# A change to a kernel

A Trainium2 kernel in raw Bass. Each change is traced through the code before it is run; then its result is given, and at the end why.

## The inputs

From the reference program:

~~~python
kernel_name = 'mk_perceiver_d1_seqx_r8_d3f6a2'
~~~

The reference program's inputs, by name, type and shape:

~~~text
x: float32 [1, 128, 512]
ctx_4096: float32 [1, 2048, 512]
mask_BxSxS2_ff0: float32 [1, 128, 2048]
L0_xattn_wq: float32 [512, 4096]
L0_xattn_wk: float32 [512, 1024]
L0_xattn_wv: float32 [512, 1024]
L0_xattn_wo: float32 [4096, 512]
L0_attn_in_proj_w: float32 [18560, 512]
L0_attn_conv_w: float32 [10240, 1, 4]
L0_attn_conv_b: float32 [10240]
L0_attn_dt_bias: float32 [128]
L0_attn_A_log: float32 [128]
L0_attn_D: float32 [128]
L0_attn_norm_weight: float32 [8192]
L0_attn_out_proj_w: float32 [512, 8192]
L0_ffn_weight_quantized: int32 [131072]
L0_ffn_weight_scales: float32 [512, 32]
L0_ffn_weight_zero_points: int32 [512, 32]
L0_ffn_bias: float32 [512]
~~~

## The kernel

This version passes the check below. Parts that the changes do not touch are left out, as marked.

~~~python
from contextlib import ExitStack
import numpy as np
import concourse.bass as bass
from concourse import mybir
F32 = mybir.dt.float32
F32R = mybir.dt.float32r
I32 = mybir.dt.int32
ALU = mybir.AluOpType
ACT = mybir.ActivationFunctionType
X_AXIS = mybir.AxisListType.X
P = 128
DM = 512
KC = DM // P
# ... lines 14 to 16 left out
G = 8
HG = 4
DH = 128
INTER = 8192
CH = INTER // 512
HC = 8
PH = 64
# ... lines 24 to 26 left out
BCC = 4
XT_TILES = INTER // P + 4 * BCC
NG = 8
QG = 32
PAIRS = (slice(0, KC // 2), slice(KC // 2, KC))
HALVES = (slice(0, DM // 2), slice(DM // 2, DM))
# ... lines 33 to 36 left out
def at_least(eng, sem, count):
    if not isinstance(count, int) or count > 0:
        eng.wait_ge(sem, count)
def keep_wait_apart(eng):
    eng.nop(nofuse=True)
def build(nc, x, mask, ctx_t, rope_k_cos, rope_k_sin, rope_q_cos, rope_q_sin, wk, wv, wq, wo, w_dt, w_bc,
          w_hs, w_gate, w_out, conv_w, conv_b, dt_bias, a_log, d_skip, norm_w, q_packed, q_scale, q_zero,
          q_bias, out):
    with ExitStack() as whole:
        def sb(name, shape, dt=F32, scope=whole):
            return scope.enter_context(nc.sbuf_tensor(name, shape, dt))
        xres = sb("xres", [P, DM])
        for_q = ExitStack()
        qx_lo = sb("qx_lo", [P, KC, P], F32R, for_q)
        qx_hi = sb("qx_hi", [P, KC, P], F32R, for_q)
        for_q.close()
        xn = sb("xn", [P, DM])
        bias_bc = sb("bias_bc", [P, DM])
# ... lines 55 to 64 left out
        attn = ExitStack()
        ctx_hi = sb("ctx_hi", [P, KC, SK], F32R, attn)
        ctx_lo = sb("ctx_lo", [P, KC, SK], F32R, attn)
        k_hi = sb("k_hi", [P, SK], F32R, attn)
# ... lines 69 to 76 left out
        third = ExitStack()
# ... lines 78 to 81 left out
        third.close()
        diagonal = ExitStack()
        diag_hi = sb("diag_hi", [P, HG, P], F32R, diagonal)
        diagonal.close()
# ... lines 86 to 92 left out
        arriving = ExitStack()
        wk_raw = sb("wk_raw", [P, KC, DH], F32, arriving)
        wv_raw = sb("wv_raw", [P, KC, DH], F32, arriving)
        wqo_raw = sb("wqo_raw", [P, KC, 512], F32, arriving)
        arriving.close()
# ... lines 98 to 108 left out
        stage = ExitStack()
        ctx_raw = sb("ctx_raw", [P, KB, KC, 512], F32, stage)
        stage.close()
        output = ExitStack()
        sb("probs_of_three", [P, HG - 1, SK], F32, output)
        attn_hi = sb("attn_hi", [P, HG, P], F32R, output)
        attn_lo = sb("attn_lo", [P, HG, P], F32R, output)
        output.close()
        turned = ExitStack()
        probs_r = sb("probs_r", [P, HG, SK], F32R, turned)
        diag_lo = probs_r[:, :, 0:P]
        turned.close()
        probs = sb("probs", [P, HG, SK], F32, attn)
        attn.close()
# ... lines 123 to 131 stand in the diff
        cw = sb("cw", [P, XT_TILES, TAPS], F32, mam)
        cb = sb("cb", [P, XT_TILES], F32, mam)
        nw = sb("nw", [P, INTER // P], F32, mam)
        d_bc = sb("d_bc", [P, MH], F32, mam)
        dtb_bc = sb("dtb_bc", [P, MH], F32, mam)
        alog_bc = sb("alog_bc", [P, MH], F32, mam)
# ... lines 138 to 156 stand in the diff
        a_dt = sb("a_dt", [P, MH], F32, mam)
        x_dt = sb("x_dt", [P, 2, HC, PH], F32, mam)
        x_skip = sb("x_skip", [P, 2, 512], F32, mam)
        gate = sb("gate", [P, 2, 512], F32, mam)
# ... lines 161 to 167 stand in the diff
        ms = sb("ms", [P, 1], F32, mam)
        ms_eps = sb("ms_eps", [P, 1], F32, mam)
        group_scale = sb("group_scale", [P, 1], F32, mam)
        mam.close()
        bank = [whole.enter_context(nc.psum_tensor(f"bank{i}", [P, 512], F32)) for i in range(8)]
        ring_a = bank[0:4]
        ring_b = bank[4:6]
        pv_bank, oq_bank = bank[6], bank[7]
        inv_sum, inv_lo = oq_bank[:, 0:HG], oq_bank[:, HG:2 * HG]
        dt_bank = bank[1]
        bc_bank = [bank[0], bank[2], bank[3], bank[4]]
# ... lines 179 to 186 stand in the diff
            attn_hi_ready attn_lo_ready ctx_hi_ready ctx_lo_ready wk_hi_ready wk_lo_ready wv_hi_ready wv_lo_ready
            kproj_ready krope_mul krope_add k_hi_ready k_lo_ready qproj_ready qrope_mul qrope_add qT_mm qT_hi_ready
            qT_lo_ready vproj_ready v_copied vT_mm v_hi_ready v_lo_ready scores_ready scores_masked neg_max_ready
            probs_ready pT_mm pt_hi_ready pt_lo_ready pv_ready inv_sum_ready inv_hi_ready inv_lo_ready diag_ready
            bcast_mm bcast_ready attn_out_ready oproj_ready res_added small_in dequant_in dt_in gate_in0 gate_in1
            hs_in0 hs_in1 wout_in0 wout_in1 dt_mm dt_step dt_act neg_a a_dt_ready bc_mm bc_tap bc_tap_added bc_conv
# ... lines 193 to 199 stand in the diff
        first_ctx_in = [whole.enter_context(nc.semaphore(f"first_ctx_in{i}")) for i in range(2)]
        ctx_in = [whole.enter_context(nc.semaphore(f"ctx_in{b}")) for b in range(KB)]
        rope_k_in = [whole.enter_context(nc.semaphore(f"rope_k_in{b}")) for b in range(KB)]
        gate_in, hs_in, wout_in, decay_in = ([s[f"{n}{i}"] for i in range(2)]
                                             for n in ("gate_in", "hs_in", "wout_in", "decay_in"))
        block = whole.enter_context(nc.Block())
        @block.sync
        def _(sp):
# ... lines 208 to 215 left out
            for i, two in enumerate(PAIRS):
# ... lines 217 to 235 left out
            with sp.Fori(2, G) as g:
# ... lines 237 to 244 left out
            sp.wait_ge(s["qproj_ready"], G)
            sp.dma_start(wqo_raw[:, :, :], wo[G - 2]).then_inc(s["wo_in"], 16)
            sp.wait_ge(s["oproj_ready"], G - 1)
            sp.dma_start(wqo_raw[:, :, :], wo[G - 1]).then_inc(s["wo_in"], 16)
            def load_decay(c, slot):
                sp.dma_start(decay[:, slot, :, :].rearrange("p h l -> p (h l)"),
                             decay_rows[c, :].partition_broadcast(P)).then_inc(decay_in[slot], 16)
            sp.wait_ge(s["vproj_ready"], KB * G)
            for i in range(BCC):
                ring, sem = (w_gate_sb, gate_in) if i < 2 else (w_out_sb, wout_in)
# ... lines 255 to 261 left out
            sp.dma_start(w_hs_sb[:, 0, :, :], w_hs[0]).then_inc(hs_in[0], 16)
            sp.dma_start(w_hs_sb[:, 1, :, :], w_hs[1]).then_inc(hs_in[1], 16)
# ... lines 264 to 267 left out
            for i in range(2):
                sp.wait_ge(s["bc_mm"], i + 1)
                sp.dma_start(w_gate_sb[:, i, :, :], w_gate[i]).then_inc(gate_in[i], 16)
            sp.wait_ge(s["step_decay_ready"], 1)
            sp.dma_start(decay_rows.rearrange("c (h l) -> (c h) l", h=HC), step_decay[:, :])\
                .then_inc(s["decay_rows_stored"], 16)
            sp.wait_ge(s["decay_rows_stored"], 16)
            for i in range(2):
                load_decay(i, i)
# ... lines 277 to 306 stand in the diff
            sp.wait_ge(s["out_stored"], 32)
        @block.tensor
        def _(pe):
            def pairs(dst, left_hi, left_lo, right_hi, right_lo, first, last):
                pe.matmul(dst, left_hi, right_hi, start=first, stop=False)
                pe.matmul(dst, left_hi, right_lo, start=False, stop=False)
                return pe.matmul(dst, left_lo, right_hi, start=False, stop=last)
            def transpose_norm(n):
# ... lines 315 to 318 left out
            def first_head(g):
                return isinstance(g, int) and g == 0
# ... lines 321 to 332 left out
            def project_q(g):
                if first_head(g):
                    pe.wait_ge(s["qx_lo_ready"], 1)
                for c in range(KC):
                    if first_head(g) and c == 0:
                        pe.wait_ge(s["first_wq_lo"], 1)
                    elif c == (2 if first_head(g) else 0):
# ... lines 340 to 394 left out
            def transpose_probs(g, t, last_head):
# ... lines 396 to 398 left out
                elif t >= 2:
# ... lines 400 to 406 left out
            def attend(g, last_head):
                for t in range(KT + 2):
# ... lines 409 to 414 left out
                    if t == sum_steps(last_head)[2]:
                        if first_head(g) or not isinstance(g, int):
# ... lines 417 to 452 left out
            with pe.Fori(0, G - 1) as g:
# ... lines 454 to 461 left out
            scores(G - 1)
            attend(G - 1, True)
            pe.wait_ge(s["wo_lo_ready"], G)
            for dst, cols in zip((oq_bank, bank[0]), HALVES):
                for h in range(HG):
                    pe.wait_ge(s["attn_lo_ready"], G + h // 2)
                    last = pairs(dst[:, 0:DM // 2], attn_hi[:, h, :], attn_lo[:, h, :], wqo_hi[:, h, cols],
# ... lines 469 to 476 left out
            def project_transposed(dst, w, done):
                for t in range(4):
                    for c in range(KC):
                        last = pe.matmul(dst[:, t * P:(t + 1) * P], w[:, c, t * P:(t + 1) * P], xnT[:, c, :],
                                         start=c == 0, stop=c == KC - 1)
                last.then_inc(done, 1)
            for i in range(BCC):
                ring, sem = (w_gate_sb, gate_in) if i < 2 else (w_out_sb, wout_in)
                pe.wait_ge(sem[i % 2], 16)
                project_transposed(bc_bank[i], ring[:, i % 2, :, :], s["bc_mm"])
                if i == 1:
                    pe.wait_ge(s["a_dt_ready"], 1)
# ... lines 489 to 502 stand in the diff
                    at_least(pe, s["out_added"], n)
                if isinstance(n, int) and n == CH // 2 - 1:
                    for dst, cols in zip((bank[6], bank[0]), HALVES):
                        for t in range(4):
                            pe.wait_ge(s["ygT_lo_ready"], 4 * (2 * n + i) + t + 1)
                            last = pairs(dst[:, 0:DM // 2], y_gT_hi[:, t, :], y_gT_lo[:, t, :], w_out_hi[:, i, t, cols],
                                         w_out_lo[:, i, t, cols], i == 0 and t == 0, i == 1 and t == 3)
                        if i == 1:
                            last.then_inc(s["out_half_mm"], 1)
                    if i == 0:
                        last.then_inc(s["out_mm"], 1)
                    return
                for t in range(4):
                    last = pairs(bank[6][:, :], y_gT_hi[:, t, :], y_gT_lo[:, t, :], w_out_hi[:, i, t, :],
                                 w_out_lo[:, i, t, :], i == 0 and t == 0, i == 1 and t == 3)
                last.then_inc(s["out_mm"], 1)
            def transpose_hs(n, i):
                c = 2 * n + i
                pe.wait_ge(s["hs_act"], c + 1)
                at_least(pe, s["x_ready"], c)
                for t in range(4):
                    last = pe.transpose(bank[3][:, t * P:(t + 1) * P], hsT[:, i, t, :], ident[:, :])
                last.then_inc(s["hsT_mm"], 1)
            def chunk_step(n, i, first, last_chunk):
                c = 2 * n + i
                if not last_chunk and not (isinstance(n, int) and n == 0):
                    hs_step(n + i, 1 - i)
                if not first:
                    transpose_hs(n, i)
                if first:
                    pe.wait_ge(s["xnT_lo_ready"], 1)
# ... lines 534 to 540 stand in the diff
                                 w_gate_lo[:, i, k, :], k == 0, k == KC - 1)
                last.then_inc(s["gate_mm"], 1)
                if first:
# ... lines 544 to 560 stand in the diff
                last.then_inc(s["ygT_mm"], 1)
            pe.wait_ge(s["bc_tap"], 4)
            pe.wait_ge(s["bc_conv"], 4)
            hs_step(0, 0)
            pe.wait_ge(s["step_decay_ready"], 1)
# ... lines 566 to 572 stand in the diff
            chunk_step(0, 1, False, False)
            with pe.Fori(1, CH // 2 - 1) as n:
                chunk_step(n, 0, False, False)
                chunk_step(n, 1, False, False)
            chunk_step(CH // 2 - 1, 0, False, False)
            chunk_step(CH // 2 - 1, 1, False, True)
            out_step(CH // 2 - 1, 1)
            def transpose_weights(c):
                for o in range(KC):
                    last = pe.transpose(bank[1 + c][:, o * P:(o + 1) * P], weights[:, o, c * P:(c + 1) * P],
# ... lines 583 to 589 left out
            for dst, cols in zip((bank[5], bank[0]), HALVES):
                for c in range(KC):
                    pe.wait_ge(s["wT_ready"], c + 1)
                    last = pe.matmul(dst[:, 0:DM // 2], xnT[:, c, :], wT[:, c, cols], start=c == 0, stop=c == KC - 1)
                last.then_inc(s["ffn_mm"], 1)
        @block.scalar
        def _(act):
# ... lines 597 to 631 left out
            def v_rest(g):
                for b in range(KB - 1):
                    v_high(g, b)
                    if b == 0 and not (isinstance(g, int) and g == 0):
# ... lines 636 to 667 left out
            ctx_high(0, PAIRS[0])
# ... lines 669 to 672 left out
            ctx_high(0, PAIRS[1])
            act.wait_ge(s["wq_in"], 16)
            for two, done in zip(PAIRS, (s["first_wq_hi"], s["wq_hi_ready"])):
                act.activation(wqo_hi[:, two, :], wqo_raw[:, two, :], ACT.Copy).then_inc(done, 1)
            act.wait_ge(ctx_in[1], 16)
            ctx_high(1, PAIRS[0])
            ctx_high(1, PAIRS[1])
# ... lines 680 to 691 left out
            with act.Fori(0, G - 1) as g:
# ... lines 693 to 699 left out
            v_high(G - 1, KB - 1)
            wo_high(G - 1)
            exps(G - 1, True)
            pt_high(G - 1, True)
            for i in range(2):
                act.wait_ge(s["attn_out_ready"], G + i)
# ... lines 706 to 718 left out
            for i in range(BCC):
                act.wait_ge(s["bc_mm"], i + 1)
                for t in range(4):
                    tile = 4 * i + t
                    act.activation(bc_acc[:, tile, :], bc_bank[i][:, t * P:(t + 1) * P], ACT.Identity,
# ... lines 724 to 728 left out
                if i == 2:
                    act.wait_ge(gate_in[0], 32)
                    act.activation(w_gate_hi[:, :, :], w_gate_sb[:, 0, :, :], ACT.Copy)\
                        .then_inc(s["gate_hi_ready"], 1)
            def bc_silu(i):
                act.wait_ge(s["bc_conv"], 4 * (i + 1))
                act.activation(bc_act[:, 4 * i:4 * i + 4, :].rearrange("p t l -> p (t l)"),
                               bc_acc[:, 4 * i:4 * i + 4, :].rearrange("p t l -> p (t l)"), ACT.Silu)\
                    .then_inc(s["bc_act_ready"], 1)
            def gate_high(n, i):
                act.wait_ge(gate_in[i], 16 * n + 32)
# ... lines 740 to 746 stand in the diff
                c = 2 * n + i
                act.wait_ge(s["hs_mm"], c + 1)
# ... lines 749 to 755 stand in the diff
            def silu_step(n, i):
                c = 2 * n + i
                act.wait_ge(s["hs_conv"], 12 * (c + 1))
                if not (isinstance(n, int) and n == 0):
                    act.wait_ge(s["hsT_mm"], c - 1)
                act.activation(hsT[:, i, :, :].rearrange("p t l -> p (t l)"),
# ... lines 762 to 770 stand in the diff
                act.activation(gate[:, i, :], bank[2][:, :], ACT.Silu).then_inc(s["gate_act"], 1)
                if not last_chunk:
                    gate_high(n + i, 1 - i)
                    silu_step(n + i, 1 - i)
                act.wait_ge(s["y_gated"], c + 1)
                if i == 0:
                    at_least(act, s["ms_sum"], n)
                if not (isinstance(n, int) and n == 0 and i == 0):
# ... lines 779 to 781 left out
                act.wait_ge(s["ygT_mm"], c + 1)
                at_least(act, s["out_mm"], c)
                for t in range(4):
                    act.activation(y_gT_hi[:, t, :], ygT_bank(t, last_chunk)[:, t * P:(t + 1) * P], ACT.Identity,
                                   scale=nw[:, bass.ds(4 * c + t, 1)]).then_inc(s["ygT_hi_ready"], 1)
# ... lines 787 to 794 left out
            with act.Fori(1, CH // 2 - 1) as n:
                chunk_act(n, 0, False)
                chunk_act(n, 1, False)
            chunk_act(CH // 2 - 1, 0, False)
            chunk_act(CH // 2 - 1, 1, True)
            for c in range(KC):
                act.wait_ge(s["wT_mm"], c + 1)
                act.activation(wT[:, c, :], bank[1 + c][:, :], ACT.Copy).then_inc(s["wT_ready"], 1)
# ... lines 803 to 806 left out
        def _(dve):
# ... lines 808 to 811 left out
            def layer_norm(n):
# ... lines 813 to 815 left out
                dve.tensor_scalar(xn[:, :], xres[:, :], mean_var[:, 0:1], rstd[:, 0:1], ALU.subtract, ALU.mult)\
                    .then_inc(s["xn_ready"], 1)
            def k_rotate(g, b):
                blk, slot = slice(b * 512, (b + 1) * 512), (b + 1) % 2
                dve.wait_ge(s["kproj_ready"], KB * g + b + 1)
                if b == 0 and not (isinstance(g, int) and g == 0):
# ... lines 822 to 827 left out
                dve.tensor_tensor(rope_a[:, slot, :], ring_a[b][:, :], cos_k[:, blk], ALU.mult)
                dve.tensor_tensor(rope_b[0:64, slot, :], ring_a[b][64:128, :], sin_k[64:128, blk], ALU.mult)
                dve.tensor_tensor(rope_b[64:128, slot, :], ring_a[b][0:64, :], sin_k[0:64, blk], ALU.mult)\
# ... lines 831 to 834 left out
            def q_rotate(g):
# ... lines 836 to 840 left out
                dve.tensor_tensor(rope_a[:, 0, :].rearrange("p (h d) -> p h d", d=DH // 2),
                                  oq_bank[:, :].rearrange("p (h d) -> p h d", d=DH // 2), cos, ALU.mult)
                dve.scalar_tensor_tensor(qb[:, :, 0, :], q[:, :, 1, :], -1.0, sin, ALU.mult, ALU.mult)
                dve.tensor_tensor(qb[:, :, 1, :], q[:, :, 0, :], sin, ALU.mult).then_inc(s["qrope_mul"], 1)
# ... lines 845 to 847 left out
            def q_low(g):
                dve.wait_ge(s["qT_hi_ready"], g + 1)
                dve.tensor_tensor(qT_lo[:, :, :].rearrange("p h t -> p (h t)"), ring_b[0][:, :],
                                  qT_hi[:, :, :].rearrange("p h t -> p (h t)").bitcast(F32), ALU.subtract)\
# ... lines 852 to 859 left out
            def v_low(g, b):
                dve.wait_ge(s["v_hi_ready"], KB * g + b + 1)
                dve.tensor_tensor(v_lo[:, 4 * b:4 * b + 4, :].rearrange("p t d -> p (t d)"), ring_b[b % 2][:, :],
                                  v_hi[:, 4 * b:4 * b + 4, :].rearrange("p t d -> p (t d)").bitcast(F32),
                                  ALU.subtract).then_inc(s["v_lo_ready"], 1)
# ... lines 865 to 883 left out
            def inverse_sums(g, last_head):
# ... lines 885 to 892 left out
                dve.tensor_scalar(inv_hi[:, :], inv_sum, 1.0, None, ALU.mult).then_inc(s["inv_hi_ready"], 1)
                dve.wait_ge(s["inv_hi_ready"], g + 1)
                dve.tensor_tensor(inv_lo, inv_sum, inv_hi[:, :].bitcast(F32), ALU.subtract)\
                    .then_inc(s["inv_lo_ready"], 1)
                dve.wait_ge(s["k_lo_ready"], KB * (g + (1 if last_head else 2)))
                dve.tensor_tensor(diag_hi[:, :, :], ident[:, :].unsqueeze(1).broadcast_to([P, HG, P]),
                                  inv_sum.unsqueeze(2).broadcast_to([P, HG, P]), ALU.mult)
            def inverse_sums_low(g):
                dve.wait_ge(s["inv_lo_ready"], g + 1)
                dve.wait_ge(s["pT_mm"], KT * g + 1)
                dve.tensor_tensor(diag_lo, ident[:, :].unsqueeze(1).broadcast_to([P, HG, P]),
                                  inv_lo.unsqueeze(2).broadcast_to([P, HG, P]), ALU.mult)\
                    .then_inc(s["diag_ready"], 1)
            def pt_low(g, last_head):
                for t in range(KT):
                    dve.wait_ge(s["pt_hi_ready"], KT * g + t + 1)
                    dve.tensor_tensor(pt_lo[t % 3], ring_b[(t + 1) % 2][:, :], pt_hi[t % 3].bitcast(F32), ALU.subtract)\
# ... lines 910 to 914 left out
            def scale_out(g):
                dve.wait_ge(s["bcast_ready"], g + 1)
                dve.wait_ge(s["pv_ready"], g + 1)
                dve.tensor_tensor(probs[:, 1, 0:512], pv_bank[:, :], probs[:, 2, 0:512], ALU.mult)\
# ... lines 919 to 923 left out
            def attn_low(g):
                dve.wait_ge(s["attn_hi_ready"], g + 1)
                dve.tensor_tensor(attn_lo[:, :, :].rearrange("p h t -> p (h t)"), probs[:, 1, 0:512],
                                  attn_hi[:, :, :].rearrange("p h t -> p (h t)").bitcast(F32), ALU.subtract)\
# ... lines 928 to 932 left out
            def ctx_low(b, i, pieces=slice(0, KC)):
                dve.wait_ge(s["ctx_hi_ready"], i)
                dve.tensor_tensor(ctx_lo[:, pieces, b * 512:(b + 1) * 512], ctx_raw[:, b, pieces, :],
                                  ctx_hi[:, pieces, b * 512:(b + 1) * 512].bitcast(F32), ALU.subtract)\
# ... lines 937 to 940 left out
            ctx_low(0, 1, PAIRS[0])
            dve.wait_ge(s["qx_hi_ready"], 1)
            dve.tensor_tensor(qx_lo[:, :, :].rearrange("p c t -> p (c t)"), oq_bank[:, :],
                              qx_hi[:, :, :].rearrange("p c t -> p (c t)").bitcast(F32), ALU.subtract)\
                .then_inc(s["qx_lo_ready"], 1)
            ctx_low(0, 2, PAIRS[1])
            for two, high, low in zip(PAIRS, ("first_wq_hi", "wq_hi_ready"), ("first_wq_lo", "wq_lo_ready")):
                dve.wait_ge(s[high], 1)
                dve.tensor_tensor(wqo_lo[:, two, :], wqo_raw[:, two, :], wqo_hi[:, two, :].bitcast(F32), ALU.subtract)\
                    .then_inc(s[low], 1)
            ctx_low(1, 3, PAIRS[0])
            ctx_low(1, 4, PAIRS[1])
# ... lines 953 to 963 left out
            with dve.Fori(0, G - 1) as g:
# ... lines 965 to 973 left out
            mask_scores(G - 1)
            pt_low(G - 1, True)
            dve.wait_ge(s["bcast_ready"], G)
            dve.wait_ge(s["pv_ready"], G)
            for i in range(2):
                two = slice(256 * i, 256 * (i + 1))
                dve.tensor_tensor(probs[:, 1, two], pv_bank[:, two], probs[:, 2, two], ALU.mult)\
                    .then_inc(s["attn_out_ready"], 1)
            for i in range(2):
                two = slice(2 * i, 2 * i + 2)
                dve.wait_ge(s["attn_hi_ready"], G + i)
                dve.tensor_tensor(attn_lo[:, two, :].rearrange("p h t -> p (h t)"), probs[:, 1, 256 * i:256 * (i + 1)],
                                  attn_hi[:, two, :].rearrange("p h t -> p (h t)").bitcast(F32), ALU.subtract)\
                    .then_inc(s["attn_lo_ready"], 1)
            for half, src in enumerate((oq_bank, bank[0])):
                cols = HALVES[half]
                dve.wait_ge(s["o_half_mm"], half + 1)
                dve.tensor_tensor(xres[:, cols], xres[:, cols], src[:, 0:DM // 2], ALU.add)\
                    .then_inc(s["xres_half_added"], 1)
                half_stats(2, half)
            def digits_of_weights():
                dve.wait_ge(s["dequant_in"], 48)
                dve.tensor_scalar(digits[:, :, :, 0], packed[:, :, :], 15, None, ALU.bitwise_and)\
                    .then_inc(s["digits_ready"], 1)
                dve.tensor_scalar(digits[:, :, :, 1], packed[:, :, :], 4, None, ALU.arith_shift_right)\
                    .then_inc(s["digits_ready"], 1)
            def subtract_zeros(rows):
                dve.wait_ge(s["digits_ready"], 2)
                for o in rows:
                    dve.tensor_tensor(weights[:, o, :].rearrange("p (g k) -> p g k", g=QG),
                                      digits[:, o, :, :].rearrange("p (g k) two -> p g (k two)", g=QG),
                                      zero_sb[:, o, :].unsqueeze(2).broadcast_to([P, QG, DM // QG]), ALU.subtract)\
# ... lines 1006 to 1013 left out
            dve.scalar_tensor_tensor(dt_t[:, 0, :], dt_x[:, :], -1.0, dt_x[:, :], ALU.mult, ALU.min)\
                .then_inc(s["dt_step"], 1)
            dve.wait_ge(s["xnT_hi_ready"], 1)
            dve.tensor_tensor(xnT_lo[:, :, :], xnT[:, :, :], xnT_hi[:, :, :].bitcast(F32), ALU.subtract)\
# ... lines 1018 to 1028 left out
            dve.tensor_tensor(dt_t[:, 2, :], dt_t[:, 2, :], dt[:, :], ALU.mult).then_inc(s["dt_step"], 1)
# ... lines 1030 to 1032 left out
            dve.tensor_tensor(dt_t[:, 2, :], dt_t[:, 2, :], dt_t[:, 1, :], ALU.mult).then_inc(s["dt_step"], 1)
# ... lines 1034 to 1038 left out
            dve.scalar_tensor_tensor(a_dt[:, :], dt[:, :], -1.0, alog_bc[:, :], ALU.mult, ALU.mult)\
# ... lines 1040 to 1042 left out
            def bc_taps(i):
                dve.wait_ge(s["bc_tap"], 4 * (i + 1))
                for k in range(1, TAPS):
                    if k > 1:
                        dve.wait_ge(s["bc_tap_added"], 4 * (2 * i + k - 1))
                    for t in range(4):
                        tile = 4 * i + t
                        dve.scalar_tensor_tensor(
                            bc_acc[:, tile, k:], bc_bank[i][:, t * P:t * P + P - k],
                            cw[:, INTER // P + tile, TAPS - 1 - k:TAPS - k], bc_acc[:, tile, k:], ALU.mult, ALU.add)\
                            .then_inc(s["bc_tap_added" if k < TAPS - 1 else "bc_conv"], 1)
            def scan_decay(n, i):
                dve.wait_ge(decay_in[i], 16 * n + 16)
                for j in range(2):
# ... lines 1057 to 1069 stand in the diff
                dve.wait_ge(s["digits_off"], KC)
                for o in range(KC):
                    last = dve.tensor_tensor(weights[:, o, :].rearrange("p (g k) -> p g k", g=QG),
# ... lines 1073 to 1083 stand in the diff
                    if last_chunk or t == 0:
                        dve.wait_ge(s["ygT_hi_ready"], 4 * c + (2 * (t // 2 + 1) if last_chunk else 4))
                    dve.scalar_tensor_tensor(y_gT_lo[:, t, :], ygT_bank(t, last_chunk)[:, t * P:(t + 1) * P],
                                             nw[:, bass.ds(4 * c + t, 1)], y_gT_hi[:, t, :].bitcast(F32),
                                             ALU.mult, ALU.subtract).then_inc(s["ygT_lo_ready"], 1)
            def conv_step(n, i):
                c = 2 * n + i
                dve.wait_ge(s["hs_tap"], 4 * (c + 1))
                for k in range(1, TAPS):
                    if k > 1:
# ... lines 1094 to 1100 stand in the diff
                dve.wait_ge(s["scale_ready"], n + 1)
                dve.scalar_tensor_tensor(xres[:, :], bank[6][:, :], group_scale[:, 0:1], xres[:, :], ALU.mult, ALU.add)\
                    .then_inc(s["out_added"], 1)
# ... lines 1104 to 1110 stand in the diff
                hs = bank[3][:, :].rearrange("p (h d) -> p h d", h=HC)
                dve.tensor_tensor(x_dt[:, i, :, :], hs, dt[:, bass.ds(HC * c, HC)].unsqueeze(2)
                                  .broadcast_to([P, HC, PH]), ALU.mult)
                dve.tensor_tensor(x_skip[:, i, :].rearrange("p (h d) -> p h d", h=HC), hs,
# ... lines 1115 to 1127 stand in the diff
                dve.wait_ge(s["x_ready"], c + 1)
                dve.tensor_tensor(bank[4][:, :], bank[4][:, :], x_skip[:, i, :], ALU.add).then_inc(s["y_sum"], 1)
                dve.wait_ge(s["y_sum"], c + 1)
                dve.wait_ge(s["gate_act"], c + 1)
                if not first_group:
                    dve.wait_ge(s["ygT_mm"], c - 1)
# ... lines 1134 to 1143 stand in the diff
            conv_step(0, 0)
# ... lines 1145 to 1150 stand in the diff
                chunk_dve(n, 0, False, False)
                chunk_dve(n, 1, False, False)
            chunk_dve(CH // 2 - 1, 0, False, False)
            chunk_dve(CH // 2 - 1, 1, False, True)
            dve.wait_ge(s["scale_ready"], CH // 2)
            for half, src in enumerate((bank[6], bank[0])):
                cols = HALVES[half]
                dve.wait_ge(s["out_half_mm"], half + 1)
                dve.scalar_tensor_tensor(xres[:, cols], src[:, 0:DM // 2], group_scale[:, 0:1], xres[:, cols],
                                         ALU.mult, ALU.add).then_inc(s["xres_half_added"], 1)
# ... lines 1161 to 1166 left out
            for half, src in enumerate((bank[5], bank[0])):
                cols = HALVES[half]
                dve.wait_ge(s["ffn_mm"], half + 1)
                dve.tensor_tensor(xres[:, cols], xres[:, cols], src[:, 0:DM // 2], ALU.add)\
                    .then_inc(s["ffn_added"], 1)
        @block.gpsimd
        def _(pool):
# ... lines 1174 to 1178 left out
            def split_weight(raw, hi, lo, arrived, hi_done, lo_done, g):
# ... lines 1180 to 1183 left out
                pool.tensor_tensor(lo[:, :, :], raw[:, :, :], hi[:, :, :].bitcast(F32), ALU.subtract)\
                    .then_inc(lo_done, 1)
            def k_low(g):
                for b in range(KB):
                    blk = slice(b * 512, (b + 1) * 512)
                    pool.wait_ge(s["k_hi_ready"], KB * g + b + 1)
                    pool.tensor_tensor(k_lo[:, blk], rope_a[:, (b + 1) % 2, :], k_hi[:, blk].bitcast(F32),
                                       ALU.subtract)\
# ... lines 1192 to 1196 left out
            def wqo_low(hi_ready, done, g):
                pool.wait_ge(hi_ready, g + 1)
                pool.tensor_tensor(wqo_lo[:, :, :], wqo_raw[:, :, :], wqo_hi[:, :, :].bitcast(F32), ALU.subtract)\
# ... lines 1200 to 1212 left out
            with pool.Fori(1, G) as g:
                split_wk(g)
                wqo_low(s["wq_hi_ready"], s["wq_lo_ready"], g)
                split_wv(g)
                k_low(g)
                wqo_low(s["wo_hi_ready"], s["wo_lo_ready"], g - 1)
            wqo_low(s["wo_hi_ready"], s["wo_lo_ready"], G - 1)
            norm_scale(2)
            def out_low(n, i):
# ... lines 1222 to 1241 stand in the diff
                pool.wait_ge(s["ms_sum"], n + 1)
                keep_wait_apart(pool)
                pool.tensor_scalar(ms_eps[:, :], ms[:, :], NG / INTER, EPS, ALU.mult, ALU.add)\
                    .then_inc(s["ms_eps_ready"], 1)
                pool.wait_ge(s["ms_eps_ready"], n + 1)
                at_least(pool, s["out_added"], n)
                pool.tensor_tensor(group_scale[:, :], ms_eps[:, :], half_neg[:, :], ALU.pow)\
                    .then_inc(s["scale_ready"], 1)
            pool.wait_ge(s["gate_hi_ready"], 1)
# ... lines 1251 to 1271 stand in the diff
def _rope_tables():
    freq = _F(1.0) / _F(10000.0) ** (np.arange(0, DH, 2, dtype=_F) / _F(DH))
    angle = np.arange(SK, dtype=_F)[:, None] * freq[None, :].astype(_F)
    cos, sin = np.cos(angle.astype(np.float64)), np.sin(angle.astype(np.float64))
    k_cos = np.concatenate([cos.T, cos.T]).astype(_F)
    k_sin = np.concatenate([sin.T, -sin.T]).astype(_F)
    q_scale = 1.0 / np.sqrt(float(DH))
    return k_cos, k_sin, (cos[:P] * q_scale).astype(_F), (sin[:P] * q_scale).astype(_F)
def kernel(**inputs):
# ... lines 1281 to 1286 left out
    gate_end, hs_end, bc_end = INTER, 2 * INTER, 2 * INTER + 2 * G * NS
    k_cos, k_sin, q_cos, q_sin = _rope_tables()
    laid = {
# ... lines 1290 to 1296 left out
        "wo": a["L0_xattn_wo"].reshape(G, HG, DH, DM).transpose(0, 2, 1, 3),
# ... lines 1298 to 1300 left out
        "w_gate": by_input(w_in[:, :gate_end], 512),
        "w_out": a["L0_attn_out_proj_w"].T.reshape(CH, 4, P, DM).transpose(0, 2, 1, 3),
# ... lines 1303 to 1308 left out
        "q_packed": a["L0_ffn_weight_quantized"].reshape(KC, P, DM // 2).transpose(1, 0, 2),
# ... lines 1310 to 1318 left out
    args.append(nc.dram_tensor("out_x", (P, DM), F32, kind="ExternalOutput").ap())
    build(nc, *args)
    r = run_bass_kernel_spmd(nc, [arrays], core_ids=[0])
    return r.results[0]["out_x"].reshape(1, P, DM)
~~~

## The check

Each version is built for the chip and then run in the instruction-level simulator with its race detector on. The run must end, and the outputs must be finite and agree with the reference within bounds. A version can fail by a data race, a semaphore race, a deadlock, NaN or inf, wrong values, a read of memory that it has not written, or a refusal by the build. The simulator fills memory that was never written with NaN and refuses most reads of bytes that still belong to an earlier tile.

## Change 1, to the kernel above

~~~diff
--- before.py
+++ after.py
@@ -123,9 +123,9 @@
         mam = ExitStack()
         arriving = ExitStack()
         w_gate_sb = sb("w_gate_sb", [P, 2, KC, 512], F32, arriving)
-        w_out_sb = sb("w_out_sb", [P, 2, KC, 512], F32, arriving)
         arriving.close()
         w_gate_lo = sb("w_gate_lo", [P, 2, KC, 512], F32R, mam)
+        w_out_sb = sb("w_out_sb", [P, 2, KC, 512], F32, mam)
         w_out_lo = sb("w_out_lo", [P, 2, KC, 512], F32R, mam)
         w_hs_sb = sb("w_hs_sb", [P, 2, KC, 512], F32, mam)
         w_dt_sb = sb("w_dt_sb", [P, KC, MH], F32, mam)
@@ -138,19 +138,22 @@
         scale_sb = sb("scale_sb", [P, KC, QG], F32, mam)
         zero_sb = sb("zero_sb", [P, KC, QG], I32, mam)
         packed = sb("packed", [P, KC, DM // 2], I32, mam)
-        digits = sb("digits", [P, KC, DM // 2, 2], I32, mam)
+        early = ExitStack()
+        digits = sb("digits", [P, KC, DM // 2, 2], I32, early)
+        early.close()
+        wT = sb("wT", [P, KC, DM], F32, mam)
         weights = sb("weights", [P, KC, DM], F32, mam)
-        wT = sb("wT", [P, KC, DM], F32, mam)
         decay = sb("decay", [P, 2, HC, P], F32, mam)
         step_decay = sb("step_decay", [P, P], F32, mam)
         squares = sb("squares", [P, 512], F32, mam)
-        bc_acc = sb("bc_acc", [P, 4 * BCC, P], F32, mam)
-        bc_act = sb("bc_act", [P, 4 * BCC, P], F32, mam)
         w_gate_hi = sb("w_gate_hi", [P, KC, 512], F32R, mam)
+        pre = ExitStack()
+        bc_acc = sb("bc_acc", [P, 4 * BCC, P], F32, pre)
+        bc_act = sb("bc_act", [P, 4 * BCC, P], F32, pre)
+        pre.close()
         w_out_hi = sb("w_out_hi", [P, 2, KC, 512], F32R, mam)
         xnT_hi = sb("xnT_hi", [P, KC, P], F32R, mam)
         xnT_lo = sb("xnT_lo", [P, KC, P], F32R, mam)
-        gm = sb("gm", [P, G, P], F32, mam)
         dt_x = sb("dt_x", [P, MH], F32, mam)
         dt_t = sb("dt_t", [P, 4, MH], F32, mam)
         dt = sb("dt", [P, MH], F32, mam)
@@ -161,7 +164,6 @@
         y = sb("y", [P, 2, 512], F32, mam)
         conv = sb("conv", [P, 2, 4, P], F32, mam)
         hsT = sb("hsT", [P, 2, 4, P], F32, mam)
-        m_t = sb("m_t", [P, 2, HC, P], F32, mam)
         y_gT_hi = sb("y_gT_hi", [P, 4, P], F32R, mam)
         y_gT_lo = sb("y_gT_lo", [P, 4, P], F32R, mam)
         square_sum = sb("square_sum", [P, 2], F32, mam)
@@ -179,8 +181,11 @@
         last_step_bank = bank[1][:, MH:MH + P]
         same_step_bank = bank[7]
         decay_rows = nc.dram_tensor("decay_rows", (CH, HC * P), F32).ap()
+        gm_bank = [bank[1], bank[5]]
         def ygT_bank(t, last_chunk):
-            return bank[3] if last_chunk and t >= 2 else bank[5]
+            return bank[3] if last_chunk and t >= 2 else bank[4]
+        def hs_bank(n, i):
+            return bank[6] if isinstance(n, int) and n == 0 and i == 1 else bank[0]
         names = """consts_ready ones_r_ready x_in mask_in tables_in bias_in wk_in wv_in
             wq_in wo_in out_stored xres_half_added norm_stats norm_agg norm_eps norm_rstd xn_ready xnT_mm xnT_ready
             qx_hi_ready qx_lo_ready first_wq_hi first_wq_lo wq_hi_ready wq_lo_ready wo_hi_ready wo_lo_ready
@@ -193,7 +198,7 @@
             bc_act_ready aT_mm step_decay_ready decay_rows_stored decay_in0 decay_in1 same_step_ready scan_ready g_mm gm_ready
             digits_ready digits_off weights_ready wT_mm wT_ready hs_mm hs_tap hs_conv hs_act hsT_mm x_ready m_ready
             gate_mm gate_act y_mm y_sum y_gated square_ready xnT_hi_ready xnT_lo_ready gate_hi_ready gate_lo_ready
-            first_gate_lo gate_lo_half wout_hi_ready wout_lo_ready last_wout_lo ygT_mm ygT_hi_ready ygT_lo_ready out_mm ms_sum
+            first_gate_lo wout_hi_ready wout_lo_ready ygT_mm ygT_hi_ready ygT_lo_ready out_mm ms_sum
             ms_eps_ready scale_ready out_added ffn_mm ffn_bias ffn_added o_half_mm out_half_mm last_exp
             last_sum_ready""".split()
         s = {n: whole.enter_context(nc.semaphore(n)) for n in names}
@@ -277,30 +282,24 @@
             for i in range(2):
                 sp.wait_ge(s["bc_mm"], i + 3)
                 sp.dma_start(w_out_sb[:, i, :, :], w_out[i]).then_inc(wout_in[i], 16)
-            def refill(n, i, hs, gate, out_w):
+            def refill(n, i, hs):
                 c = 2 * n + i
                 if hs:
                     sp.wait_ge(s["hs_mm"], c + 2)
                     sp.dma_start(w_hs_sb[:, 1 - i, :, :], w_hs[c + 3]).then_inc(hs_in[1 - i], 16)
-                if gate:
-                    sp.wait_ge(s["m_ready"], c + 1)
-                    load_decay(c + 2, i)
-                if gate:
-                    sp.wait_ge(s["gate_mm"], c + 1)
-                    sp.dma_start(w_gate_sb[:, i, :, :], w_gate[c + 2]).then_inc(gate_in[i], 16)
-                if out_w:
-                    sp.wait_ge(s["out_mm"], c)
-                    sp.dma_start(w_out_sb[:, 1 - i, :, :], w_out[c + 1]).then_inc(wout_in[1 - i], 16)
+                sp.wait_ge(s["gate_mm"], c + 1)
+                sp.dma_start(w_gate_sb[:, i, :, :], w_gate[c + 2]).then_inc(gate_in[i], 16)
+                sp.wait_ge(s["wout_lo_ready"], c + 1)
+                sp.dma_start(w_out_sb[:, i, :, :], w_out[c + 2]).then_inc(wout_in[i], 16)
+                sp.wait_ge(s["y_mm"], c + 1)
+                load_decay(c + 2, i)
             sp.wait_ge(s["hs_mm"], 1)
             sp.dma_start(w_hs_sb[:, 0, :, :], w_hs[2]).then_inc(hs_in[0], 16)
-            refill(0, 0, True, True, False)
-            refill(0, 1, True, True, True)
-            with sp.Fori(1, CH // 2 - 2) as n:
-                refill(n, 0, True, True, True)
-                refill(n, 1, True, True, True)
-            refill(CH // 2 - 2, 0, True, True, True)
-            refill(CH // 2 - 2, 1, False, True, True)
-            refill(CH // 2 - 1, 0, False, False, True)
+            with sp.Fori(0, CH // 2 - 2) as n:
+                refill(n, 0, True)
+                refill(n, 1, True)
+            refill(CH // 2 - 2, 0, True)
+            refill(CH // 2 - 2, 1, False)
             for i, cols in enumerate(HALVES):
                 sp.wait_ge(s["ffn_added"], i + 1)
                 sp.dma_start(out[:, cols], xres[:, cols]).then_inc(s["out_stored"], 16)
@@ -489,14 +488,13 @@
                     pe.transpose(last_step_bank, a_dt[:, :], ident[:, :]).then_inc(s["aT_mm"], 1)
             def hs_step(n, i):
                 pe.wait_ge(hs_in[i], 16 * n + 16)
-                if not (isinstance(n, int) and n == 0):
-                    pe.wait_ge(s["hs_conv"], 12 * (2 * n + i - 1))
-                project_transposed(bank[i], w_hs_sb[:, i, :, :], s["hs_mm"])
+                if isinstance(n, int) and n == 1 and i == 0:
+                    pe.wait_ge(s["hs_conv"], 12)
+                elif not (isinstance(n, int) and n == 0):
+                    pe.wait_ge(s["hs_conv"], 12 * (2 * n + i))
+                project_transposed(hs_bank(n, i), w_hs_sb[:, i, :, :], s["hs_mm"])
             def out_step(n, i):
-                if isinstance(n, int) and n == CH // 2 - 1 and i == 1:
-                    pe.wait_ge(s["last_wout_lo"], 2)
-                else:
-                    pe.wait_ge(s["wout_lo_ready"], 2 * n + i + 1)
+                pe.wait_ge(s["wout_lo_ready"], 2 * n + i + 1)
                 if not (isinstance(n, int) and n == CH // 2 - 1):
                     pe.wait_ge(s["ygT_lo_ready"], 4 * (2 * n + i + 1))
                 if i == 0:
@@ -534,7 +532,6 @@
                     pe.wait_ge(s["first_gate_lo"], 1)
                 else:
                     pe.wait_ge(s["gate_lo_ready"], c)
-                    pe.wait_ge(s["gate_lo_half"], c)
                 at_least(pe, s["gate_act"], c)
                 for k in range(KC):
                     last = pairs(bank[2][:, :], xnT_hi[:, k, :], xnT_lo[:, k, :], w_gate_hi[:, k, :],
@@ -544,17 +541,15 @@
                     transpose_hs(n, i)
                     hs_step(1, 0)
                 pe.wait_ge(s["x_ready"], c + 1)
-                pe.wait_ge(s["m_ready"], c + 1)
-                at_least(pe, s["y_gated"], c)
+                pe.wait_ge(s["m_ready"], 2 * c + 2)
+                at_least(pe, s["ygT_lo_ready"], 4 * c)
                 for h in range(HC):
-                    last = pe.matmul(bank[4][:, h * PH:(h + 1) * PH], m_t[:, i, h, :], x_dt[:, i, h, :],
+                    last = pe.matmul(bank[4][:, h * PH:(h + 1) * PH], decay[:, i, h, :], x_dt[:, i, h, :],
                                      start=True, stop=True)
                 last.then_inc(s["y_mm"], 1)
                 if not first:
                     out_step(n + i - 1, 1 - i)
                 pe.wait_ge(s["y_gated"], c + 1)
-                if not (isinstance(n, int) and n == 0 and i == 0):
-                    pe.wait_ge(s["ygT_lo_ready"], 4 * c)
                 for t in range(4):
                     last = pe.transpose(ygT_bank(t, last_chunk)[:, t * P:(t + 1) * P], y[:, i, t * P:(t + 1) * P],
                                         ident[:, :])
@@ -566,7 +561,7 @@
             hs_step(0, 1)
             pe.wait_ge(s["bc_act_ready"], BCC)
             for g in range(G):
-                last = pe.matmul(bank[5 + g // 4][:, (g % 4) * P:(g % 4 + 1) * P], bc_act[:, g, :], bc_act[:, 8 + g, :],
+                last = pe.matmul(gm_bank[g // 4][:, (g % 4) * P:(g % 4 + 1) * P], bc_act[:, g, :], bc_act[:, 8 + g, :],
                                  start=True, stop=True)
             last.then_inc(s["g_mm"], 1)
             chunk_step(0, 0, True, False)
@@ -740,7 +735,9 @@
                 act.activation(w_gate_hi[:, :, :], w_gate_sb[:, i, :, :], ACT.Copy).then_inc(s["gate_hi_ready"], 1)
             def out_high(n, i):
                 act.wait_ge(wout_in[i], 16 * n + 32)
-                if not (isinstance(n, int) and n == 0):
+                if isinstance(n, int) and n == 0:
+                    act.wait_ge(s["g_mm"], 1)
+                else:
                     act.wait_ge(s["out_mm"], 2 * n + i - 1)
                 act.activation(w_out_hi[:, i, :, :], w_out_sb[:, i, :, :], ACT.Copy).then_inc(s["wout_hi_ready"], 1)
             def tap_step(n, i):
@@ -749,7 +746,7 @@
                 if not (isinstance(n, int) and n == 0):
                     act.wait_ge(s["hs_act"], c - 1)
                 for t in range(4):
-                    act.activation(conv[:, i, t, :], bank[i][:, t * P:(t + 1) * P], ACT.Identity,
+                    act.activation(conv[:, i, t, :], hs_bank(n, i)[:, t * P:(t + 1) * P], ACT.Identity,
                                    bias=cb[:, bass.ds(4 * c + t, 1)],
                                    scale=cw[:, bass.ds(4 * c + t, 1), 3:4].rearrange("p a b -> p (a b)"))\
                         .then_inc(s["hs_tap"], 1)
@@ -762,9 +759,9 @@
                                conv[:, i, :, :].rearrange("p t l -> p (t l)"), ACT.Silu).then_inc(s["hs_act"], 1)
             def chunk_act(n, i, last_chunk):
                 c = 2 * n + i
+                out_high(n, i)
                 if not last_chunk:
                     tap_step(n + i, 1 - i)
-                out_high(n, i)
                 act.wait_ge(s["gate_mm"], c + 1)
                 if not (isinstance(n, int) and n == 0):
                     act.wait_ge(s["y_gated"], c - 1)
@@ -1057,13 +1054,18 @@
                     heads = decay[:, i, 4 * j:4 * j + 4, :].rearrange("p h l -> p (h l)")
                     dve.tensor_tensor_scan(heads, heads, same_step_bank[:, :], 0.0, ALU.mult, ALU.max)\
                         .then_inc(s["scan_ready"], 1)
+            def decay_products(n, i):
+                for j in range(2):
+                    heads = decay[:, i, 4 * j:4 * j + 4, :].rearrange("p h l -> p (h l)")
+                    dve.wait_ge(s["scan_ready"], 2 * (2 * n + i) + j + 1)
+                    dve.tensor_tensor(heads, heads, gm_bank[j][:, :], ALU.mult).then_inc(s["m_ready"], 1)
             for i in range(BCC):
                 bc_taps(i)
             def make_gm():
                 dve.wait_ge(s["g_mm"], 1)
                 for j in range(2):
-                    dve.tensor_tensor(gm[:, 4 * j:4 * j + 4, :],
-                                      bank[5 + j][:, :].rearrange("p (g l) -> p g l", g=4),
+                    dve.tensor_tensor(gm_bank[j][:, :].rearrange("p (g l) -> p g l", g=4),
+                                      gm_bank[j][:, :].rearrange("p (g l) -> p g l", g=4),
                                       upper[:, :].unsqueeze(1).broadcast_to([P, 4, P]), ALU.mult)\
                         .then_inc(s["gm_ready"], 1)
             def scale_weights():
@@ -1073,11 +1075,6 @@
                                              weights[:, o, :].rearrange("p (g k) -> p g k", g=QG),
                                              scale_sb[:, o, :].unsqueeze(2).broadcast_to([P, QG, DM // QG]), ALU.mult)
                 last.then_inc(s["weights_ready"], 1)
-            def gate_low(n, i):
-                dve.wait_ge(s["gate_hi_ready"], 2 * n + i + 1)
-                dve.tensor_tensor(w_gate_lo[:, i, PAIRS[1], :], w_gate_sb[:, i, PAIRS[1], :],
-                                  w_gate_hi[:, PAIRS[1], :].bitcast(F32), ALU.subtract)\
-                    .then_inc(s["gate_lo_ready"], 1)
             def ygT_low(n, i, last_chunk=False):
                 c = 2 * n + i
                 for t in range(4):
@@ -1094,7 +1091,7 @@
                         dve.wait_ge(s["hs_conv"], 12 * c + 4 * (k - 1))
                     for t in range(4):
                         w = cw[:, bass.ds(4 * c + t, 1), TAPS - 1 - k:TAPS - k].rearrange("p a b -> p (a b)")
-                        dve.scalar_tensor_tensor(conv[:, i, t, k:], bank[i][:, t * P:t * P + P - k], w,
+                        dve.scalar_tensor_tensor(conv[:, i, t, k:], hs_bank(n, i)[:, t * P:t * P + P - k], w,
                                                  conv[:, i, t, k:], ALU.mult, ALU.add).then_inc(s["hs_conv"], 1)
             def add_group(n):
                 dve.wait_ge(s["out_mm"], 2 * (n + 1))
@@ -1104,7 +1101,6 @@
                 dve.wait_ge(s["out_added"], n + 1)
             def chunk_dve(n, i, first_group, last_chunk):
                 c = 2 * n + i
-                last_but_one = isinstance(n, int) and n == CH // 2 - 1 and i == 0
                 dve.wait_ge(s["hsT_mm"], c + 1)
                 if not first_group:
                     dve.wait_ge(s["y_mm"], c - 1)
@@ -1115,13 +1111,7 @@
                                   d_bc[:, bass.ds(HC * c, HC)].unsqueeze(2).broadcast_to([P, HC, PH]), ALU.mult)\
                     .then_inc(s["x_ready"], 1)
                 if last_chunk:
-                    ygT_low(n, 0)
-                    add_group(n - 1)
                     scale_weights()
-                    dve.wait_ge(s["wout_hi_ready"], CH)
-                    dve.tensor_tensor(w_out_lo[:, 1, PAIRS[1], :], w_out_sb[:, 1, PAIRS[1], :],
-                                      w_out_hi[:, 1, PAIRS[1], :].bitcast(F32), ALU.subtract)\
-                        .then_inc(s["last_wout_lo"], 1)
                 else:
                     conv_step(n + i, 1 - i)
                 dve.wait_ge(s["y_mm"], c + 1)
@@ -1134,10 +1124,8 @@
                     dve.wait_ge(s["square_ready"], c - 1)
                 dve.tensor_tensor(y[:, i, :], bank[4][:, :], gate[:, i, :], ALU.mult).then_inc(s["y_gated"], 1)
                 if not last_chunk:
-                    gate_low(n + i, 1 - i)
                     scan_decay(n + i, 1 - i)
-                if last_but_one:
-                    return
+                    decay_products(n + i, 1 - i)
                 ygT_low(n, i, last_chunk)
                 if i == 0 and not first_group:
                     add_group(n - 1)
@@ -1145,6 +1133,8 @@
             make_gm()
             dve.wait_ge(s["same_step_ready"], 1)
             scan_decay(0, 0)
+            dve.wait_ge(s["gm_ready"], 2)
+            decay_products(0, 0)
             chunk_dve(0, 0, True, False)
             chunk_dve(0, 1, True, False)
             with dve.Fori(1, CH // 2 - 1) as n:
@@ -1222,20 +1212,10 @@
                 pool.wait_ge(s["wout_hi_ready"], 2 * n + i + 1)
                 pool.tensor_tensor(w_out_lo[:, i, :, :], w_out_sb[:, i, :, :], w_out_hi[:, i, :, :].bitcast(F32),
                                    ALU.subtract).then_inc(s["wout_lo_ready"], 1)
-            def decay_products(n, i):
-                c = 2 * n + i
-                if isinstance(n, int) and n == 0 and i == 0:
-                    pool.wait_ge(s["gm_ready"], 2)
-                elif not (isinstance(n, int) and n == 0):
-                    pool.wait_ge(s["y_mm"], c - 1)
-                pool.wait_ge(s["scan_ready"], 2 * c + 2)
-                pool.tensor_tensor(m_t[:, i, :, :], decay[:, i, :, :], gm[:, :, :], ALU.mult)\
-                    .then_inc(s["m_ready"], 1)
-            def gate_low_half(n, i):
+            def gate_low(n, i):
                 pool.wait_ge(s["gate_hi_ready"], 2 * n + i + 1)
-                pool.tensor_tensor(w_gate_lo[:, i, PAIRS[0], :], w_gate_sb[:, i, PAIRS[0], :],
-                                   w_gate_hi[:, PAIRS[0], :].bitcast(F32), ALU.subtract)\
-                    .then_inc(s["gate_lo_half"], 1)
+                pool.tensor_tensor(w_gate_lo[:, i, :, :], w_gate_sb[:, i, :, :], w_gate_hi[:, :, :].bitcast(F32),
+                                   ALU.subtract).then_inc(s["gate_lo_ready"], 1)
             def group_norm(n):
                 pool.wait_ge(s["square_ready"], 2 * (n + 1))
                 pool.tensor_tensor(ms[:, :], square_sum[:, 0:1], square_sum[:, 1:2], ALU.add).then_inc(s["ms_sum"], 1)
@@ -1251,21 +1231,17 @@
             pool.tensor_tensor(w_gate_lo[:, 0, :, :], w_gate_sb[:, 0, :, :], w_gate_hi[:, :, :].bitcast(F32),
                                ALU.subtract).then_inc(s["first_gate_lo"], 1)
             def chunk_pool(n, i):
-                decay_products(n, i)
                 if i == 0 and not (isinstance(n, int) and n == 0):
                     group_norm(n - 1)
                 out_low(n, i)
-                gate_low_half(n + i, 1 - i)
+                gate_low(n + i, 1 - i)
             chunk_pool(0, 0)
             chunk_pool(0, 1)
             with pool.Fori(1, CH // 2 - 1) as n:
                 chunk_pool(n, 0)
                 chunk_pool(n, 1)
             chunk_pool(CH // 2 - 1, 0)
-            decay_products(CH // 2 - 1, 1)
-            pool.wait_ge(s["wout_hi_ready"], CH)
-            pool.tensor_tensor(w_out_lo[:, 1, PAIRS[0], :], w_out_sb[:, 1, PAIRS[0], :],
-                               w_out_hi[:, 1, PAIRS[0], :].bitcast(F32), ALU.subtract).then_inc(s["last_wout_lo"], 1)
+            out_low(CH // 2 - 1, 1)
             group_norm(CH // 2 - 1)
             norm_scale(3)
 _F = np.float32
~~~

### Trace

1. Hunks in order.
 - Allocation: `w_out_sb` leaves `arriving` and gets its own 16 KiB before `w_out_lo`. `digits` goes into `early` and `wT` takes its place. `bc_acc`/`bc_act` go into `pre`, under `w_out_hi`. `gm` and `m_t` are removed.
 - PSUM: `gm_bank` is banks 1 and 5, `ygT_bank` is bank 4 (3 for the last chunk's t>=2), and `hs_bank` is bank 6 for chunk 1, else bank 0.
 - Semaphores: `gate_lo_half` and `last_wout_lo` are removed.
 - SP: `refill` is rewritten.
 - PE: `hs_step`, `out_step` and `chunk_step` waits change, and the gm matmuls change bank.
 - ACT: `out_high` moves first and waits on `g_mm`; taps use `hs_bank`.
 - DVE: gains `decay_products`, loses `gate_low`, and the last two chunks become regular.
 - Pool: `gate_low` is whole, and the last `out_low` is whole.

2. Overlay `w_out_hi` on `bc_acc`, `bc_act`. Sizes: 16·128·4 = 8 KiB each, against 2·4·512·4 = 16 KiB. Can `out_high(0, 0)` overwrite live data? It waits `g_mm` 1. The gm matmuls, the only printed readers of `bc_act`, wait `bc_act_ready` 4; each silu behind that count waited `bc_conv` and read `bc_acc`. Both buffers are dead at `g_mm`. Closed for slot 0, and for slot 1 by the same wait.

3. Overlay `wT` on `digits`, 8 KiB each. `wT` is written after `wT_mm`, which needs the finished `weights`; `scale_weights` waits `digits_off` KC, which counts the subtractions that read `digits`. Closed.

4. `w_gate_lo` over `w_gate_sb`, as before. `gate_low` subtracts in place at equal offsets. The refill waits `gate_mm` c+1, and that matmul waited `gate_lo_ready` (for chunk 0, `first_gate_lo`). Counts: `gate_low(n + i, 1 - i)` waits `gate_hi_ready` c+2 and brings `gate_lo_ready` to c+1; chunk c+1 on PE waits c+1. The single `w_gate_hi` is rewritten only after ACT's `gate_mm` c+1 wait. Closed, and nothing needs `gate_lo_half`.

5. `w_out_sb` refill: `wait_ge(s["wout_lo_ready"], c + 1)`, then `w_out[c + 2]`. Pool's `out_low` is the last reader of the raw slot and itself waited for ACT's copy. `wout_in[i]` is 16 (bc), 32 (chunk 0 or 1), 48 (chunk 2 or 3); `out_high` waits 16n+32, so 48 at n=1. `w_out_hi`/`w_out_lo` reuse: `out_mm` c-1 covers chunk c-2, the same slot. Closed.

6. SP trips. c=0 waits `hs_mm` 2, `gate_mm` 1, `wout_lo_ready` 1, `y_mm` 1, and loads w_hs[3], gate 2, out 2, decay 2. Middle c=6: `hs_mm` 8, the others 7; loads w_hs[9] and index 8. c=12 loads w_hs[15]; c=13 loads gate, out and decay 15. All indices end at 15. Does the sequence starve anyone? ACT chunk c's `out_high` needs refill c-2, whose counts come from chunk c-2 or before (`hs_mm` c is from the projection in PE chunk c-2 or earlier). DVE chunk c's scan of c+1 needs refill c-1, ending on `y_mm` c, from PE chunk c-1. No backward edge.

7. `hs_bank`. Projection 0 is in bank 0, projection 1 in bank 6, 2 onward in bank 0. Projection 2 waits `hs_conv` 12, so convolution 0 is done. Projection 3, in `chunk_step(1, 0)`, waits 12·3 = 36: convolutions 0 to 2. DVE does convolution 2 in chunk 1 before waiting on `y_mm`, so PE cannot be blocking it. Middle: projection 9 waits 108; last: 15 waits 180. `hs_conv` also follows ACT's taps, since `conv_step` waits `hs_tap`. In symbolic loops all three engines choose bank 0. Closed.

8. Bank 6 passes from projection 1 to `out_step(0, 0)`. PE issues that after `transpose_hs(0, 1)`, which waited `hs_act` 2, and `silu_step` waited `hs_conv` 24. Readers are finished. Final use of bank 0 for output halves follows `hs_act` 16 likewise.

9. gm banks. Bank 1 held dt and the transposed a_dt; PE waits `step_decay_ready` 1 first, at the point where projection 1 used to overwrite that bank. Bank 5 is no longer ygT's. `make_gm` has one PSUM input (`upper` is SBUF), and so has `decay_products`, within the Trainium skill's PSUM limit of one PSUM tensor input for VectorE. Writes are fp32. `gm_ready` 2 is waited before the first product; each product waits `scan_ready` 2c+j+1. Four `start` matmuls share a bank but nothing accumulates, so the cleared bits do no harm.

10. `decay` now holds the product. `m_ready` rises twice per chunk, and PE waits 2c+2: 2, 4, ... 32. Reload waits `y_mm` c+1, after the matmuls read it. The next scan waits `decay_in`. Closed.

11. Bank 4 is shared by y and its transpose. PE matmuls y, DVE adds and gates, PE waits `y_gated` c+1, then transposes into bank 4; ACT and DVE read it; the next y matmul waits `ygT_lo_ready` 4c. For c=1 that is 4, for c=15 it is 60. DVE's low copy waits `ygT_hi_ready`, so ACT is also done. For c=0 the bc reads of bank 4 ended before `bc_act_ready` 4. At c=15, DVE reads bank 4 after hi count 62 while ACT goes on in bank 3: different banks. Bank 3's earlier readers end at `x_ready`. Closed.

12. Last chunks. `chunk_dve(7, 0)` now runs `ygT_low` and `add_group(6)`: `out_mm` 14 comes from PE chunk 14 before its `y_gated` wait, and `scale_ready` 7 from Pool's `group_norm(6)`. PE's `out_added` 7 in chunk 15 follows. `out_step(7, 1)` waits `wout_lo_ready` 16, given by the new `out_low(7, 1)`. The old `last_wout_lo` waiters are all gone. Transposes of `weights` into banks 1 to 4 come after `out_step(7, 1)`, which waited `ygT_lo_ready` 64; the gm reads in bank 1 precede `weights_ready` on DVE. Bank 5 for the ffn is free likewise.

13. Placement against attention. `w_gate_sb` and `w_out_sb` keep the first 32 KiB. `w_hs_sb` moves from offset 32 to 48 KiB, and the small tables move up by 16 KiB. Could their DMAs now land on live attention data? Any waits in lines 255-261 and 264-267, and the attention layout in 69-76, are left out; this cannot be settled. Compute-written buffers are used only after attention. Total space shrinks: +16 KiB against 8+16+4+8 KiB saved.

14. Weighing: the riskiest new access is the y matmul into bank 4 over the previous transpose, closed by `at_least(pe, s["ygT_lo_ready"], 4 * c)`. Every traced count and overlay closes. The remaining doubt is a data race from the moved `w_hs_sb` load, whose guard is not printed. The forecast is a pass.

Verdict before the run: it passes the check (chance of passing: 69 in 100).

### Result

The version failed with a data race.

~~~text
RaceCondition: Single-core race (core 0)
WRITE(w_dt_sb) without proper synchronization with prior op READ(k_hi) which is PE instruction #2245, but this WRITE is only synchronized with PE instructions through #2238. The current op is SDMA packets on HWDGE queue of SP (qSPDynamicHW) engines 0,1,2,3,4,5,6,7,8,9,10,11,12,13,14,15 (#53 on engine 0).
Prior Instruction I-843 :  PE Matmult out=[dt.float32@bank0_set:[[512, 128], [1, 512]]] in=[dt.float32r@k_hi_set:[[2048, 128], [1, 512]], dt.float32r@qT_lo_set:[[512, 128], [1, 128]]] start_tensor_calc=False stop_tensor_calc=True tile_size=(128, 128) tile_position=(0, 0)  update:S[scores_ready]++1
Current Instruction I-120 :  SP DMACopy out=[dt.float32@w_dt_sb_set:[[512, 128], [1, 512]]] in=[dt.float32@in_w_dt_set:[[512, 128], [1, 512]]] queue=qSPDynamicHW mode=Copy oob_is_err=True cce_op=AluOpType.bypass single_packet=False ant_dge_precooked=True  update:S[dt_in]+=16
~~~

## Trying a fix

The message says SP's `w_dt_sb` load writes bytes of `k_hi` without being ordered after PE instruction #2245, which reads them; the load is synchronized with PE only through #2238. `mam` starts where `attn` started. `ctx_hi` and `ctx_lo` take 32 KiB each, so `k_hi` occupies 64 to 72 KiB. Giving `w_out_sb` its own 16 KiB moved `w_dt_sb` from 48 to 64 KiB. SP's printed wait on `vproj_ready` is enough for dead ctx bytes, not for `scores(G - 1)`. The tables behind slip likewise: from `cw` through `packed` they now reach about 74.3 KiB. A repair must return all these DMA destinations below 64 KiB. Moving the compute-written `w_out_lo` behind `packed` does so without delaying any load, and keeps `w_out_sb` separate.

~~~diff
--- before.py
+++ after.py
@@ -127,5 +127,4 @@
         w_gate_lo = sb("w_gate_lo", [P, 2, KC, 512], F32R, mam)
         w_out_sb = sb("w_out_sb", [P, 2, KC, 512], F32, mam)
-        w_out_lo = sb("w_out_lo", [P, 2, KC, 512], F32R, mam)
         w_hs_sb = sb("w_hs_sb", [P, 2, KC, 512], F32, mam)
         w_dt_sb = sb("w_dt_sb", [P, KC, MH], F32, mam)
@@ -139,4 +138,5 @@
         zero_sb = sb("zero_sb", [P, KC, QG], I32, mam)
         packed = sb("packed", [P, KC, DM // 2], I32, mam)
+        w_out_lo = sb("w_out_lo", [P, 2, KC, 512], F32R, mam)
         early = ExitStack()
         digits = sb("digits", [P, KC, DM // 2, 2], I32, early)
~~~

`w_hs_sb` returns to 32 KiB, `w_dt_sb` to 48, and `packed` ends near 58.3 KiB, so the early loads regain their former bytes in dead ctx space. `w_out_lo` now spans about 58.3 to 74.3 KiB, but Pool first writes it after `wout_hi_ready`, which follows `g_mm` and the attention. Later offsets and the total are unchanged. A second fault hidden in the new DVE or bank order remains possible, though its counts close; a pass is likely. Chance of passing: 88 in 100.

The patched version passed the check.

The run confirms that keeping the early loads below 64 KiB suffices; the patched version was not run on a chip. The patch cures the fault and adds no wait. It gives up nothing of the change: only the order of the buffers differs. That the `vproj_ready` wait guards the `w_dt_sb` load, and that #2245 stands in `scores(G - 1)`, are guesses at left-out lines. The message reports a missing order, not that the write landed before the read. The try's "must" is too strong: a wait for the last count of `scores_ready` before the table loads would also order those that land on `k_hi`. The end of `packed` lay past 72 KiB, over a buffer whose line is left out, so whether that wait would cover it too cannot be read here.

## Why change 1 failed

A DMA into space that another engine has used needs a wait that covers that engine's last use of the bytes it lands on. Before the change, placement protected these loads: every early table lay within the ctx pair, which the printed wait likely shows to be free.

A chip would be exposed too: the Trainium skill says engines synchronize only through semaphores, so the DMA may overwrite keys still to be read. Not run.

The trace in hindsight. Step 13 saw that `w_hs_sb` and the small tables move up 16 KiB, then stopped at "the attention layout in 69-76, are left out; this cannot be settled". The buffers that matter for the reported race stand before that gap: `ctx_hi`, `ctx_lo`, `k_hi`.

The missing check was to compare the end of the ctx pair with the new offsets. `ring_a = bank[0:4]`, indexed as `ring_a[b]` over 512-column blocks, points to four blocks, so 64 KiB for the pair. With `vproj_ready` as the printed guard and `scores(G - 1)` following the PE loop, a table loaded at 64 KiB was the suspect.

Step 14 also named the wrong buffer. `w_hs_sb` at 48 to 64 KiB still fits inside ctx, and its loads are printed after the printed wait on `vproj_ready`, so "whose guard is not printed" was wrong too. Its "Every traced count and overlay closes" passes over the one overlay that step 13 had left open. The trace's ranking put the bank 4 access first although its own open doubt was the larger risk.

To carry over. When a change adds, moves or lengthens a buffer in a region that reuses freed space, recompute the offset of every buffer that it shifts, and check which old buffer each now covers against the wait that orders its first write.
